# Transformer layer with cross attention, top-k sparse attention and ternary feed-forward

A Trainium2 kernel in raw Bass, and a series of changes to it. Each change is traced through the code, then its result is given.

The kernel projects tokens, runs a cross attention over batch and head groups, a dense attention, a top-6 sparse attention and a feed-forward network with ternary weights. Matrix products run on PE, often with an operand split into a high and a low part, while the vector engine and ScalarE evacuate PSUM and share the splitting, normalising and comparing with gpsimd. The cross attention uses hand-counted semaphores through `wait`; the other stages use `Line`, where `did` raises an engine's own semaphore and returns a mark, and `need` waits for a mark unless that engine has already waited for as high a value. Buffers with two to four slots are reused through marks kept in lists such as `p1_free` and `hs_free`. `ternary_place` gives a raw weight tensor and its ternary form the same bytes, so each quarter is replaced in place.

## The inputs

The reference program's inputs, by name, type and shape:

~~~text
x: float32 [8, 64, 512]
ctx_2048: float32 [8, 1601, 512]
L0_xattn_ln_w: float32 [512]
L0_xattn_ln_b: float32 [512]
L0_xattn_wq: float32 [2048, 512]
L0_xattn_wq_scale: float32 []
L0_xattn_q_in_scale: float32 [512]
L0_xattn_wqx: float32 [2048, 512]
L0_xattn_wqx_scale: float32 []
L0_xattn_qx_in_scale: float32 [512]
L0_xattn_wk: float32 [1024, 512]
L0_xattn_wk_scale: float32 []
L0_xattn_k_in_scale: float32 [512]
L0_xattn_wv: float32 [1024, 512]
L0_xattn_wv_scale: float32 []
L0_xattn_v_in_scale: float32 [512]
L0_xattn_w_kv_x: float32 [2048, 512]
L0_xattn_qln_w: float32 [128]
L0_xattn_qln_b: float32 [128]
L0_xattn_kln_w: float32 [128]
L0_xattn_kln_b: float32 [128]
L0_xattn_qxln_w: float32 [128]
L0_xattn_qxln_b: float32 [128]
L0_xattn_kxln_w: float32 [128]
L0_xattn_kxln_b: float32 [128]
L0_xattn_wproj: float32 [512, 4096]
L0_xattn_proj_w_scale: float32 []
L0_xattn_proj_in_scale: float32 []
L0_xattn_proj_smooth: float32 [4096]
L0_attn_gamma: float32 [512]
L0_attn_beta: float32 [512]
L0_attn_W1: float32 [128, 512]
L0_attn_b1: float32 [128]
L0_attn_W2: float32 [64, 128]
L0_attn_b2: float32 [64]
L0_attn_W3: float32 [1, 64]
L0_attn_b3: float32 [1]
L0_attn_Wqkv: float32 [192, 512]
L0_attn_bqkv: float32 [192]
L0_attn_Wout: float32 [512, 64]
L0_attn_bout: float32 [512]
L0_ffn_w1: float32 [2048, 512]
L0_ffn_b1: float32 [2048]
L0_ffn_w2: float32 [512, 2048]
L0_ffn_b2: float32 [512]
~~~

## The kernel

This version passes the check below. Parts that the changes do not touch are left out, as marked.

~~~python
from contextlib import ExitStack
import concourse.bass as bass
from concourse import mybir
P = 128
F32 = mybir.dt.float32
F32R = mybir.dt.float32r
BF16 = mybir.dt.bfloat16
FP8 = mybir.dt.float8e4
ALU = mybir.AluOpType
ACT = mybir.ActivationFunctionType
AX = mybir.AxisListType
EPS = 1e-5
SCALE = float(P) ** -0.5
ds = bass.ds
def cross_attention(nc, sems, ctx_t, ctx_n, q_dram, row_dram, wk_dram, wv_dram, rstd_dram, out_dram, ident_dram):
    B, SK, E = ctx_n.shape
    KP = ctx_t.shape[3]
    G = q_dram.shape[1]
    C = E // P
    NT = -(-SK // P)
    LAST = SK - (NT - 1) * P
    NG = -(-NT // 4)
    THIRD = KP // 3
    CH = [(0, 402), (402, 400), (802, 400), (1202, 400)]
    T0 = 3 * C
    PIECES = T0 + NT
    RING = 5
    assert KP % 6 == 0 and KP == CH[-1][0] + CH[-1][1] and PIECES % RING == 0 and G % 2 == 0
    NSTEP = B * G
    PE, DVE, ACT_, POOL, SP = nc.tensor, nc.vector, nc.scalar, nc.gpsimd, nc.sync
    with ExitStack() as stack:
        def sb(name, shape, dt=F32):
            return stack.enter_context(nc.sbuf_tensor(name, shape, dt))
        def ps(name, shape):
            return stack.enter_context(nc.psum_tensor(name, shape, F32))
        def sem(name):
            return sems.enter_context(nc.semaphore(name))
# ... lines 38 to 107 left out
        s_carry = {SP: sem("s_carry_sp"), POOL: sem("s_carry_pool"), DVE: sem("s_carry_dve")}
        def wait(eng, s, value):
            if not (isinstance(value, int) and value <= 0):
                eng.wait_ge(s, value)
                if not isinstance(value, int) and eng in (SP, POOL):
                    eng.sem_inc(s_carry[eng], 1)
        def hi_engine(k):
            return ACT_
        def lo_engine(k):
            return DVE
        def upto(engine_of, eng, k):
            return sum(engine_of(i) is eng for i in range(k + 1))
        def wait_split(eng, b, k):
            for who, s in s_lo.items():
                wait(eng, s, b * upto(lo_engine, who, PIECES - 1) + upto(lo_engine, who, k))
        def load_piece(b, k):
            bb, kk = (b, k - RING) if k >= RING else (b - 1, k - RING + PIECES)
            who = lo_engine(kk)
            wait(SP, s_lo[who], bb * upto(lo_engine, who, PIECES - 1) + upto(lo_engine, who, kk))
            if k < T0:
                third, c = divmod(k, C)
                src, dst = ctx_t[b, c, :, third * THIRD:(third + 1) * THIRD], stage[:, k % RING, :]
            else:
                t = k - T0
                rows = P if t < NT - 1 else LAST
                src, dst = ctx_n[b, t * P:t * P + rows, :], stage[0:rows, k % RING, 0:E]
            SP.dma_start(dst, src).then_inc(s_stage[k % RING], 16)
        def load_wk(n, g):
            wait(SP, s_wk, n)
            SP.dma_start(wk_raw[:], wk_dram[:, g, :, :]).then_inc(s_wkin, 16)
        def load_wv(n, g):
            wait(SP, s_wv, n)
            SP.dma_start(wv_raw[:], wv_dram[:, :, g * P:(g + 1) * P]).then_inc(s_wvin, 16)
        def load_q(n, b, g):
            wait(SP, s_q, n - 1)
            wait(SP, s_bias, n - 1)
            SP.dma_start(q_raw[:, g % 2, 0:P], q_dram[b, g, :, :]).then_inc(s_qin[g % 2], 16)
            SP.dma_start(q_raw[:, g % 2, P:P + 1], row_dram[b, g, :].rearrange("(r a) -> r a", a=1)).then_inc(s_qin[g % 2], 16)
        def split_piece(b, k):
# ... lines 147 to 165 left out
            wait(le, s_hi[he], b * upto(hi_engine, he, PIECES - 1) + upto(hi_engine, he, k))
            le.tensor_tensor(lo, src, hi.bitcast(F32), ALU.subtract).then_inc(s_lo[le], 1)
        def split_wk(n, g):
            wait(POOL, s_wkin, 16 * (n + 1))
            wait(POOL, s_kx, 4 * (n - 1))
            POOL.tensor_scalar(wk_hi[:, g % 2, :, :], wk_raw[:], 1.0, None, ALU.mult).then_inc(s_wkh, 1)
            wait(POOL, s_wkh, n + 1)
            POOL.tensor_tensor(wk_lo[:, g % 2, :, :], wk_raw[:], wk_hi[:, g % 2, :, :].bitcast(F32),
                               ALU.subtract).then_inc(s_wk, 1)
        def split_wv(n):
            wait(POOL, s_wvin, 16 * (n + 1))
            wait(POOL, s_o, n)
            POOL.tensor_copy(wv_hi[:], wv_raw[:]).then_inc(s_wvh, 1)
            wait(POOL, s_wvh, n + 1)
            POOL.tensor_tensor(wv_lo[:], wv_raw[:], wv_hi[:].bitcast(F32), ALU.subtract).then_inc(s_wv, 1)
        def split_q(n, b, g):
            nth = b * (G // 2) + g // 2 + 1
            wait(POOL, s_qin[g % 2], 32 * nth)
            wait(POOL, s_sc, 4 * n)
            q = q_raw[:, g % 2, 0:P]
            POOL.tensor_copy(q_hi[:], q).then_inc(s_qh, 1)
            wait(POOL, s_qh, n + 1)
            POOL.tensor_tensor(q_lo[:], q, q_hi[:].bitcast(F32), ALU.subtract).then_inc(s_q, 1)
        def keys(n, b, g, j):
            c0, w = CH[j]
# ... lines 191 to 206 left out
            khi = kx_hi[:, g % 2, c0:c0 + w]
            ACT_.activation(khi, out, ACT.Copy).then_inc(s_kxh, 1)
            wait(ACT_, s_sql, c - 1)
            ACT_.activation(sq[:, c_par(j), 0:w], out, ACT.Square).then_inc(s_sq, 1)
            wait(DVE, s_sq, c + 1)
            DVE.tensor_tensor(kx_lo[:, g % 2, c0:c0 + w], out, khi.bitcast(F32),
                              ALU.subtract).then_inc(s_kxl, 1)
            wait(DVE, s_ssq, c - 1)
            DVE.tensor_copy(sq_hi[:, c_par(j), 0:w], sq[:, c_par(j), 0:w]).then_inc(s_sqh, 1)
            wait(DVE, s_sqh, c + 1)
            DVE.tensor_tensor(sq_lo[:, c_par(j), 0:w], sq[:, c_par(j), 0:w],
                              sq_hi[:, c_par(j), 0:w].bitcast(F32), ALU.subtract).then_inc(s_sql, 1)
        def c_par(j):
            return j % 2
        def key_squares(n, j):
# ... lines 222 to 226 left out
            PE.matmul(ssq_ps[:, 0:w], ones_r[:], sq_lo[:, c_par(j), 0:w],
                      start=False, stop=True).then_inc(s_ssq, 1)
            wait(ACT_, s_ssq, c + 1)
            if j == 0:
                wait(ACT_, s_col, 16 * n)
            ACT_.activation(ssq_row[0:1, c0:c0 + w], ssq_ps[0:1, 0:w], ACT.Copy,
                            scale=1.0 / P).then_inc(s_ssqe, 1)
        def key_rstd(n, b, g):
            wait(ACT_, s_ssqe, 4 * (n + 1))
            wait(ACT_, s_var, n)
            ACT_.dma_start(ssq_col[:], ssq_row[0:1, :]).then_inc(s_col, 16)
            wait(POOL, s_col, 16 * (n + 1))
            wait(POOL, s_pow, n)
            POOL.tensor_scalar(var_col[:], ssq_col[:], EPS, None, ALU.add).then_inc(s_var, 1)
            wait(POOL, s_var, n + 1)
            wait(POOL, s_rst, 16 * n)
            POOL.tensor_tensor(rstd_col[:], var_col[:], minus_half[:], ALU.pow).then_inc(s_pow, 1)
            wait(POOL, s_pow, n + 1)
            POOL.dma_start(rstd_dram[b, g, :].rearrange("(p t) -> p t", p=P), rstd_col[:]).then_inc(s_rst, 16)
        def spread_rstd(n, b, g):
            wait(SP, s_rst, 16 * (n + 1))
            wait(SP, s_ttr, 4 * n)
            SP.dma_start(rstd_bc[:], rstd_dram[b, g, 0:KP].partition_broadcast(P)).then_inc(s_bc, 16)
        def scores(n, g, j):
# ... lines 251 to 258 left out
            PE.matmul(out, q_hi[:], kx_lo[:, g % 2, c0:c0 + w], start=False, stop=False)
            PE.matmul(out, q_lo[:], kx_hi[:, g % 2, c0:c0 + w], start=False, stop=True).then_inc(s_sc, 1)
            v = min(w, SK - c0)
            if j == 0:
# ... lines 263 to 266 left out
            DVE.tensor_tensor_reduce(prob[:, c0:c0 + v], sc_ps[:, c_par(j), 0:v], rstd_bc[:, c0:c0 + v],
                                     1.0, -3.0e38, ALU.mult, ALU.max, chunk_max[:, j:j + 1]).then_inc(s_ttr, 1)
        def softmax_bias(n, g):
            row_term = q_raw[:, g % 2, P:P + 1]
            wait(DVE, s_ttr, 4 * (n + 1))
            wait(DVE, s_q, n + 1)
            DVE.tensor_reduce(row_max[:], chunk_max[:], AX.X, ALU.max).then_inc(s_max, 1)
            wait(DVE, s_max, n + 1)
            DVE.tensor_scalar(neg_bias[:], row_max[:], row_term, -SCALE, ALU.add, ALU.mult).then_inc(s_neg, 1)
            wait(DVE, s_neg, n + 1)
            wait(DVE, s_exp, n)
            DVE.scalar_tensor_tensor(exp_bias[:], row_term, SCALE, neg_bias[:], ALU.mult,
                                     ALU.add).then_inc(s_bias, 1)
        def exponentials(n):
            wait(ACT_, s_bias, n + 1)
            wait(ACT_, s_inv, n)
            ACT_.activation(prob[:, 0:SK], prob[:, 0:SK], ACT.Exp, bias=exp_bias[:, 0:1], scale=SCALE,
                            accum_out=row_sum[:]).then_inc(s_exp, 1)
        def tiles(t):
            return range(4 * t, min(4 * t + 4, NT))
        def prob_t(n, t):
# ... lines 288 to 303 left out
            wait(ACT_, s_u, d - 1)
            ACT_.activation(hi, src, ACT.Copy).then_inc(s_pth, 1)
            wait(DVE, s_pth, d + 1)
            DVE.tensor_tensor(lo, src, hi.bitcast(F32), ALU.subtract).then_inc(s_ptl, 1)
        def values(n, b, g, t):
            d = NG * n + t
# ... lines 310 to 320 left out
        def value_norm(n):
            wait(DVE, s_exp, n + 1)
            wait(DVE, s_ue, n)
            DVE.reciprocal(inv_sum[:], row_sum[:]).then_inc(s_inv, 1)
            wait(ACT_, s_inv, n + 1)
            wait(ACT_, s_u, NG * (n + 1))
            wait(ACT_, s_utr, n)
            ACT_.activation(u_sb[:], u_ps[:], ACT.Copy, scale=inv_sum[:, 0:1]).then_inc(s_ue, 1)
        def value_t(n):
            wait(PE, s_ue, n + 1)
# ... lines 331 to 336 left out
            wait(ACT_, s_o, n)
            ACT_.activation(ut_hi[:], src, ACT.Copy).then_inc(s_uth, 1)
            wait(DVE, s_uth, n + 1)
            DVE.tensor_tensor(ut_lo[:], src, ut_hi[:].bitcast(F32), ALU.subtract).then_inc(s_utl, 1)
        def output(n, b, g):
            wait(PE, s_utl, n + 1)
            wait(PE, s_wv, n + 1)
            wait(PE, s_ptl, NG * n + 4)
            for i in range(C):
                for m, (lhs, rhs) in enumerate(((wv_hi, ut_hi), (wv_hi, ut_lo), (wv_lo, ut_hi))):
                    mm = PE.matmul(t_ps[:, 1, 0:P], lhs[:, i, :], rhs[:, i, :],
                                   start=(i == 0 and m == 0), stop=(i == C - 1 and m == 2))
            mm.then_inc(s_o, 1)
            wait(DVE, s_o, n + 1)
            wait(DVE, s_out[g % 2], 16 * (b * (G // 2) + g // 2))
            DVE.tensor_copy(o_sb[:, g % 2, :], t_ps[:, 1, 0:P]).then_inc(s_oe, 1)
            wait(SP, s_oe, n + 1)
            S = P // 2
            dst = out_dram[16 + 2 * g:18 + 2 * g, :, :].rearrange("h d s -> d h s")[:, :, ds(b * S, S)]
            SP.dma_start(dst, o_sb[:, g % 2, :].rearrange("d (h s) -> d h s", h=2)).then_inc(s_out[g % 2], 16)
        def step(b, g, first=0, last=3):
# ... lines 358 to 374 left out
            left = list(left)
            def refill(place):
                for _ in range(min(at.get(place, 0), len(left))):
                    kk = left.pop(0)
                    split_piece(whose, kk)
                    if kk + RING < PIECES:
                        load_piece(whose, kk + RING)
# ... lines 382 to 453 left out
        for eng in (PE, ACT_, POOL):
            eng.wait_ge(s_const, 4)
        PE.wait_ge(s_ident, 16)
        load_wk(0, 0)
# ... lines 458 to 474 left out
class Line:
    def __init__(self, nc, stack, n_dma=32):
        self.of = {e: stack.enter_context(nc.semaphore(f"line_{n}")) for n, e in
                   (("pe", nc.tensor), ("dve", nc.vector), ("act", nc.scalar), ("pool", nc.gpsimd))}
        self.count = {e: 0 for e in self.of}
        self.dma_sems = [stack.enter_context(nc.semaphore(f"line_dma{i}")) for i in range(n_dma)]
        self.dma_count = [0] * n_dma
        self.n_dma = 0
        self.met = {}
    def did(self, eng, ins):
        self.count[eng] += 1
        ins.then_inc(self.of[eng], 1)
        return self.of[eng], self.count[eng]
    def need(self, eng, *marks):
        for mark in marks:
            if mark is None:
                continue
            s, v = mark
            if self.met.get((eng, s), 0) < v:
                eng.wait_ge(s, v)
                self.met[eng, s] = v
    def dma(self, queue, out, in_, *marks):
        i = self.n_dma % len(self.dma_sems)
        self.n_dma += 1
        s = self.dma_sems[i]
        self.need(queue, *marks)
        if self.dma_count[i]:
            self.need(queue, (s, 16 * self.dma_count[i]))
        self.dma_count[i] += 1
        queue.dma_start(out, in_).then_inc(s, 16)
        return s, 16 * self.dma_count[i]
    def drain(self, *queues):
        for q in queues:
            for s, n in zip(self.dma_sems, self.dma_count):
                if n:
                    self.need(q, (s, 16 * n))
COLS = {}
N_COLS = 0
# ... lines 513 to 518 left out
ROWS = {}
N_ROWS = 0
# ... lines 521 to 524 left out
class Tokens:
    def __init__(self, nc, line, stack, dram, tag):
        self.nc, self.line, self.dram = nc, line, dram
        sb = lambda name, shape, dt=F32: stack.enter_context(nc.sbuf_tensor(f"{name}_{tag}", shape, dt))
        self.cols = sb("cols", [P, N_COLS])
        self.rows = sb("rows", [P, N_ROWS])
        self.ident = sb("ident", [P, P])
        self.const = [line.dma(nc.sync, self.cols[:], dram["cols"]),
                      line.dma(nc.sync, self.rows[:], dram["rows"][0, :].partition_broadcast(P)),
                      line.dma(nc.sync, self.ident[:], dram["ident"])]
        self.minus_half = sb("minus_half_t", [P, 4])
        line.need(nc.gpsimd, line.did(nc.gpsimd, nc.gpsimd.memset(self.minus_half[:], -0.5)))
    def col(self, name, i=0):
        a = COLS[name][0] + i
        return self.cols[:, a:a + 1]
    def row(self, name):
        a, b = ROWS[name]
        return self.rows[:, a:b]
    def layernorm(self, pool, src, dst, mark):
        nc, line = self.nc, self.line
        stats, mv, ve, rstd = pool
        V, G = nc.vector, nc.gpsimd
        line.need(V, mark)
        for t in range(4):
            m = line.did(V, V.bn_stats(stats[:, t, :], src[:, t, :]))
            line.need(V, m)
            m = line.did(V, V.bn_aggr(mv[:, t, :], stats[:, t, :]))
        line.need(G, m)
        m = line.did(G, G.tensor_scalar(ve[:], mv[:, :, 1], EPS, None, ALU.add))
        line.need(G, m)
        m = line.did(G, G.tensor_tensor(rstd[:], ve[:], self.minus_half[:], ALU.pow))
        line.need(V, m)
        for t in range(4):
            m = line.did(V, V.tensor_scalar(dst[:, t, :], src[:, t, :], mv[:, t, 0:1], rstd[:, t:t + 1],
                                            ALU.subtract, ALU.mult))
        return m
    def norm_pool(self, stack, tag):
        sb = lambda name, shape: stack.enter_context(self.nc.sbuf_tensor(f"{name}_{tag}", shape, F32))
        return sb("stats", [P, 4, 6]), sb("mv", [P, 4, 2]), sb("ve", [P, 4]), sb("rstd", [P, 4])
    def to_features(self, src, dst, banks, mark, scale=None, shift=None):
        nc, line = self.nc, self.line
        line.need(nc.tensor, mark, *self.const)
        line.need(nc.scalar, *self.const)
        free = [None] * len(banks)
        for c in range(4):
            bank = banks[c % len(banks)]
            line.need(nc.tensor, free[c % len(banks)])
            for t in range(4):
                ins = nc.tensor.transpose(bank[:, t * P:(t + 1) * P], src[:, t, c * P:(c + 1) * P], self.ident[:])
            m = line.did(nc.tensor, ins)
            line.need(nc.scalar, m)
            if scale is None:
                ins = nc.scalar.activation(dst[:, c, :], bank[:], ACT.Copy)
            else:
                ins = nc.scalar.activation(dst[:, c, :], bank[:], ACT.Identity,
                                           scale=self.col(scale, c), bias=self.col(shift, c))
            m = free[c % len(banks)] = line.did(nc.scalar, ins)
        return m
    def quantize_steps(self, tmp, src, recip, dst, dst_free, *marks):
        nc, line = self.nc, self.line
        V, A = nc.vector, nc.scalar
# ... lines 586 to 605 left out
    def quant_tmp(self, stack, tag):
        sb = lambda name, dt: stack.enter_context(self.nc.sbuf_tensor(f"{name}_{tag}", [P, 4, 512], dt))
        return (sb("t1", F32), sb("t2", BF16), sb("c2", BF16), sb("a8", FP8), sb("h8", FP8), sb("g8", FP8),
                sb("d", BF16))
def project_tokens(nc, line, tk):
    dram = tk.dram
    PE, V, A, G, SP = nc.tensor, nc.vector, nc.scalar, nc.gpsimd, nc.sync
    need, did, dma = line.need, line.did, line.dma
    with ExitStack() as stack:
        sb = lambda name, shape, dt=F32: stack.enter_context(nc.sbuf_tensor(name, shape, dt))
        ps = lambda name, shape: stack.enter_context(nc.psum_tensor(name, shape, F32))
# ... lines 617 to 626 left out
        with ExitStack() as inner:
            x_sb = inner.enter_context(nc.sbuf_tensor("x_a", [P, 4, 512], F32))
            x1 = inner.enter_context(nc.sbuf_tensor("x1_a", [P, 4, 512], F32))
            pool = tk.norm_pool(inner, "a")
            m = dma(SP, x_sb[:], dram["x"].rearrange("(t p) e -> p t e", p=P))
            m = tk.layernorm(pool, x_sb, x1, m)
            m = tk.layernorm(pool, x1, x_sb, m)
# ... lines 634 to 636 left out
            did(V, V.reciprocal(recip[:], tk.cols[:, a:a + 16]))
            for i, s in enumerate(("wq_scale", "wqx_scale", "wk_scale", "wv_scale")):
                m_sc = did(V, V.tensor_scalar(w_sc[:, 4 * i:4 * i + 4], tk.cols[:, a + 4 * i:a + 4 * i + 4],
                                              tk.row(s), None, ALU.mult))
            need(V, m_sc, m_ln)
            need(A, m_sc)
        tmp = tk.quant_tmp(stack, "a")
        w_raw = sb("w_raw", [P, 2, 4, 512])
        w_hi = sb("w_hi", [P, 2, 4, 512], F32R)
        w_lo = sb("w_lo", [P, 2, 4, 512], F32R)
        stats = sb("stats_h", [P, 4, 4, 6])
        mv = sb("mv_h", [P, 4, 4, 2])
        ve = sb("ve_h", [P, 4, 4])
# ... lines 650 to 655 left out
        blocks = ([("wqxT", 1, 4 * i, "qx", i) for i in range(4)] + [("wqT", 0, 4 * i, "q", i) for i in range(4)] +
                  [("wkT", 2, 4 * i, "k", i) for i in range(2)] + [("wvT", 3, 4 * i, "v", i) for i in range(2)])
        used_raw, used_w = [None, None], [None, None]
        mm_free, tr_free = [None] * 4, [None] * 2
        qn_free, st_free = [None] * 4, [None] * 4
        landed = {}
        def load_block(n):
            w, _, _, _, i = blocks[n]
            landed[n] = dma(SP, w_raw[:, n % 2, :, :],
                            dram[w].rearrange("(c p) o -> p c o", p=P)[:, :, 512 * i:512 * i + 512], used_raw[n % 2])
# ... lines 666 to 669 left out
        m_raw = dma(SP, raw.rearrange("p (c o) -> p c o", c=4),
                    dram["wkvxT"].rearrange("(c p) o -> p c o", p=P)[:, :, 0:1024])
        row_free, rows_stored = [None] * 2, []
        quant_of, xq_free, split, at = {}, [None, None], {}, {}
        prev_qx, stored, row_terms = [], [], []
        def quantize(n):
            w, sc, head, kind, blk = blocks[n]
            if sc in quant_of:
                return
            slot = len(quant_of) % 2
            quant_of[sc] = None
            for m in tk.quantize_steps(tmp, lnT, recip[:, 4 * sc:4 * sc + 4], xq[:, slot, :, :], xq_free[slot]):
                quant_of[sc] = (slot, m)
                yield m
        def weights_high(n, c):
            r, sc = n % 2, blocks[n][1]
            need(A, landed[n], used_w[r])
            split[n, c] = did(A, A.activation(w_hi[:, r, c, :], w_raw[:, r, c, :], ACT.Copy,
                                              scale=w_sc[:, 4 * sc + c:4 * sc + c + 1]))
        def weights_low(n, c):
            r, sc = n % 2, blocks[n][1]
            need(V, landed[n], used_w[r], split[n, c])
            split[n] = used_raw[r] = did(V, V.scalar_tensor_tensor(
                w_lo[:, r, c, :], w_raw[:, r, c, :], w_sc[:, 4 * sc + c:4 * sc + c + 1],
                w_hi[:, r, c, :].bitcast(F32), ALU.mult, ALU.subtract))
            if c == 3 and n + 2 < len(blocks):
                load_block(n + 2)
        def product(i):
            n, t = divmod(i, 4)
            w, sc, head, kind, blk = blocks[n]
            r, u, bank = n % 2, i % 4, mm_ps[:, i % 4, :]
            slot, m_xq = quant_of[sc]
            need(PE, split[n], m_xq, mm_free[u])
            for c in range(4):
                for part in (w_hi, w_lo):
# ... lines 705 to 837 left out
        def scores(i):
            t, gh = units[i]
            u, bank = i % 2, mm_ps[:, i % 2, :]
            need(PE, mm_free[u])
            for gi in range(4):
                g = 4 * gh + gi
                for b2 in range(2):
                    tok = slice(t * P + b2 * 64, t * P + b2 * 64 + 64)
                    ins = PE.matmul(bank[:, (2 * gi + b2) * 64:(2 * gi + b2 + 1) * 64], qT[:, g, 2 * t + b2, :],
                                    kT[:, g, tok], start=True, stop=True)
            s_ready[i] = did(PE, ins)
        def less_maximum(i):
            u = i % 2
            s3 = mm_ps[:, u, :].rearrange("p (k j) -> p k j", j=64)
            need(V, s_ready[i], p_free[u])
            need(V, did(V, V.tensor_reduce(mx[:, u, :], s3, AX.X, ALU.max)))
            mm_free[u] = did(V, V.tensor_tensor(prob[:, u, :].rearrange("p (k j) -> p k j", j=64), s3,
                                                mx[:, u, :].unsqueeze(2).broadcast_to([P, 8, 64]), ALU.subtract))
        def exponentials(i):
            u = i % 2
            need(A, mm_free[u])
            p_ready[i] = did(A, A.activation(prob[:, u, :], prob[:, u, :], ACT.Exp, scale=SCALE))
        def normalise_sum(i):
            u = i % 2
            p3 = prob[:, u, :].rearrange("p (k j) -> p k j", j=64)
            need(V, p_ready[i])
            need(V, did(V, V.tensor_reduce(sm[:, u, :], p3, AX.X, ALU.add)))
            need(V, did(V, V.reciprocal(inv[:, u, :], sm[:, u, :])))
            p_ready[i] = did(V, V.tensor_tensor(p3, p3, inv[:, u, :].unsqueeze(2).broadcast_to([P, 8, 64]), ALU.mult))
# ... lines 867 to 907 left out
def project_out(nc, line, tk, x2):
    dram = tk.dram
    PE, V, A, G, SP = nc.tensor, nc.vector, nc.scalar, nc.gpsimd, nc.sync
    need, did, dma = line.need, line.did, line.dma
    with ExitStack() as stack:
        sb = lambda name, shape, dt=F32: stack.enter_context(nc.sbuf_tensor(name, shape, dt))
        acc = stack.enter_context(nc.psum_tensor("acc_ps", [P, 4, 512], F32))
# ... lines 915 to 927 left out
        free, raw_in, w_in, steps = [None] * 2, {}, {}, {}
        def load_heads(n, *marks):
            raw_in[n] = dma(SP, raw[:, n % 2, :, :],
                            dram["cat"][4 * n:4 * n + 4, :, :].rearrange("f d s -> d f s"), *marks)
        def load_weights(n, *marks):
            w_in[n] = dma(SP, w_raw[:, n % 2, :, :],
                          dram["wprojT"][512 * n:512 * n + 512, :].rearrange("(f d) o -> d f o", d=P), *marks)
        def start(n):
            r = n % 2
            steps[n] = tk.quantize_steps(tmp[r], raw[:, r, :, :], recip[:, 4 * n:4 * n + 4], catq[:, r, :, :],
                                         free[r], raw_in[n], m_r)
            m = next(steps[n])
            if n + 2 < 8:
                load_heads(n + 2, m)
# ... lines 942 to 969 left out
def sparse_attention(nc, line, tk, x2, x3, w1_place, landed, mark):
    dram = tk.dram
    PE, V, A, G, SP = nc.tensor, nc.vector, nc.scalar, nc.gpsimd, nc.sync
    need, did, dma = line.need, line.did, line.dma
    BIG = 3.0e38
    TOPK = 6
    with ExitStack() as stack:
        sb = lambda name, shape, dt=F32: stack.enter_context(nc.sbuf_tensor(name, shape, dt))
        ps = lambda name, shape: stack.enter_context(nc.psum_tensor(name, shape, F32))
# ... lines 979 to 1030 left out
        with ExitStack() as inner:
            vx_in = inner.enter_context(nc.sbuf_tensor("y2_d", [P, 4, 8, 2, 64], F32))
# ... lines 1033 to 1048 left out
        for b2 in range(2):
            hr = slice(64 * b2, 64 * b2 + 64)
            did(A, A.activation(qbd[hr, :, b2, :], s_ps[hr, 1, :].rearrange("p (k h s) -> p k h s", h=2, s=64)[:, :, b2, :],
                                ACT.Identity, bias=tk.col("bq")[hr, :]))
            did(A, A.activation(k2[hr, :, :], s_ps[hr, 2, :].rearrange("p (k h s) -> p k h s", h=2, s=64)[:, :, b2, :],
                                ACT.Identity, bias=tk.col("bk")[hr, :]))
            m_qk = did(A, A.activation(w3b[hr, b2:b2 + 1], tk.col("w3")[hr, :], ACT.Copy))
        need(V, m_v)
        need(V, did(V, V.tensor_tensor(v2[:], v_ps[:].rearrange("p (b e) -> p b e", b=8),
                                       tk.row("bv").unsqueeze(1).broadcast_to([P, 8, 64]), ALU.add)))
        m_vb = did(V, V.tensor_tensor(vblk[:].rearrange("p b (k x) -> p (b k) x", x=4),
                                      v2[:].rearrange("p b (k x) -> p (b k) x", x=4),
                                      halfmask[:].unsqueeze(1).broadcast_to([P, P, 4]), ALU.mult))
        sim2 = sb("sim2", [P, 4, 72])
        m_i = did(G, G.memset(sim2[:], -BIG))
        moved = []
        with ExitStack() as inner:
            isb = lambda name, shape: inner.enter_context(nc.sbuf_tensor(name, shape, F32))
            pair1 = isb("pair1", [P, 4, 64, 64])
            pair2 = isb("pair2", [P, 4, 512])
            simx = isb("simx", [2, 2, 1024])
            below = yT[:].rearrange("p c s -> p (c s)")
            m_w1 = m_y2
            p1_free, p2_free, b_free, row_free = [None] * 4, [None] * 4, [None] * 2, [None] * 2
            p2_ready, sx_free = {}, [(), ()]
            need(V, m_h)
            need(G, m_h)
            need(PE, m_qk, m_vb)
            def last_layer(m):
                k, ch = divmod(m, 8)
                bank = (sim_ps, v_ps)[m % 2]
                need(PE, p2_ready[m], row_free[m % 2])
                mark = p2_free[m % 4] = did(PE, PE.matmul(bank[0:2, :], w3b[:], pair2[:, m % 4, :], start=True, stop=True))
                r, h = m // 2 % 2, m % 2
                need(A, mark, *(sx_free[r] if h == 0 else ()))
                mark = row_free[m % 2] = did(A, A.activation(simx[:, r, 512 * h:512 * h + 512], bank[0:2, :],
                                                             ACT.Identity, bias=tk.row("b3")[0:2, :]))
                if h == 1:
                    i0 = 8 * (ch - 1)
                    sx_free[r] = [dma(SP, sim2[64 * b2 + i0:64 * b2 + i0 + 16, k, 0:64],
                                      simx[b2:b2 + 1, r, :].rearrange("o (i j) -> o i j", j=64), mark, m_i)
                                  for b2 in range(2)]
                    moved.extend(sx_free[r])
            for k in range(4):
                m_r = [None] * 2
                for b2 in range(2):
                    b, r = 2 * k + b2, (2 * k + b2) % 4
                    eng = V if b2 == 0 else G
                    need(eng, p1_free[r])
                    hb, hh = hTb[:, b * 64:(b + 1) * 64], hT[:, b * 64:(b + 1) * 64]
                    m = did(eng, eng.tensor_tensor(pair1[:, r, :, :], hb.unsqueeze(2).broadcast_to([P, 64, 64]),
                                                   hh.unsqueeze(1).broadcast_to([P, 64, 64]), ALU.subtract))
                    need(A, m)
                    m_r[b2] = did(A, A.activation(pair1[:, r, :, :], pair1[:, r, :, :], ACT.Relu))
                need(PE, *m_r)
                m_w1 = ternary_quarter(nc, line, w1_place, k, below[:], thr, m_thr, m_w1)
                for ch in range(8):
                    item = 8 * k + ch
                    need(PE, b_free[ch % 2])
                    for b2 in range(2):
                        r = (2 * k + b2) % 4
                        ins = PE.matmul(b_ps[64 * b2:64 * b2 + 64, ch % 2, :], w2[:],
                                        pair1[:, r, 8 * ch:8 * ch + 8, :].rearrange("p i j -> p (i j)"),
                                        start=True, stop=True)
                    m = did(PE, ins)
                    need(V, m, p2_free[item % 4])
                    p2_ready[item] = b_free[ch % 2] = did(V, V.tensor_scalar(
                        pair2[:, item % 4, :], b_ps[:, ch % 2, :], tk.col("b2"), 0.0, ALU.add, ALU.max))
                    if item >= 1:
                        last_layer(item - 1)
                p1_free[(2 * k) % 4] = p1_free[(2 * k + 1) % 4] = m
            last_layer(31)
            for e in (PE, V, A, G):
                need(e, *moved)
        picked = sb("picked", [P, 4, 72])
        mask = sb("mask", [P, 4, 64])
        top = sb("top", [P, 4, 8])
        need(V, did(V, V.tensor_tensor(sim2[:, :, 0:64], sim2[:, :, 0:64],
                                       offdiag[:].unsqueeze(1).broadcast_to([P, 4, 64]), ALU.mult)))
        for k in range(4):
            m = did(V, V.max(top[:, k, :], sim2[:, k, 0:64]))
        need(V, m)
        need(V, did(V, V.memset(top[:, :, TOPK:8], -BIG)))
        for k in range(4):
            m = did(V, V.match_replace(picked[:, k, :], top[:, k, :], sim2[:, k, :], BIG))
        need(V, m)
        m_mask = did(V, V.tensor_scalar(mask[:], picked[:, :, 0:64], BIG, -1.0e30, ALU.not_equal, ALU.mult))
        need(V, m_mask)
        kblk = sb("kblk", [P, 2, 32, 64])
        sc = sb("sc_d", [P, 32, 64])
        prob = sb("prob_d", [P, 2, 32, 64])
        probT = sb("probT_d", [P, 4, 512])
        mx = sb("mx_d", [P, 32])
        sm = sb("sm_d", [P, 32])
        inv = sb("inv_d", [P, 32])
        ao = sb("ao_d", [P, 4, 64])
        aoT = sb("aoT_d", [64, 512])
        need(G, m_qk)
        need(V, m_qk)
        kb_free, pr_free, pr_ready = [None] * 2, [None] * 2, [None] * 2
        ao_free, s_free, sc_free, pt_free, b_free = None, None, None, None, [None] * 2
        def weigh(k):
            nonlocal s_free, sc_free
            r = k % 2
            need(G, kb_free[r])
            m = did(G, G.tensor_tensor(kblk[:, r, :, :], k2[:, k, :].unsqueeze(1).broadcast_to([P, 32, 64]),
                                       blockmask[:].unsqueeze(2).broadcast_to([P, 32, 64]), ALU.mult))
            need(PE, m, s_free)
            for i in range(4):
                ins = PE.matmul(s_ps[:, i, :], qbd[:, k, :, :].rearrange("p b s -> p (b s)"),
                                kblk[:, r, 8 * i:8 * i + 8, :].rearrange("p h s -> p (h s)"), start=True, stop=True)
            m = kb_free[r] = did(PE, ins)
            need(V, m, sc_free)
            s3 = s_ps[:].rearrange("p i (h j) -> p (i h) j", j=64)
            m = s_free = did(V, V.scalar_tensor_tensor(sc[:], s3, 2.0 ** -0.5,
                                                       mask[:, k, :].unsqueeze(1).broadcast_to([P, 32, 64]),
                                                       ALU.mult, ALU.add))
            need(V, m)
            need(V, did(V, V.tensor_reduce(mx[:], sc[:], AX.X, ALU.max)))
            need(V, pr_free[r])
            m = did(V, V.tensor_tensor(prob[:, r, :, :], sc[:], mx[:].unsqueeze(2).broadcast_to([P, 32, 64]),
                                       ALU.subtract))
            sc_free = m
        def exponentials(k):
            r = k % 2
            need(A, sc_free)
            pr_ready[r] = did(A, A.activation(prob[:, r, :, :], prob[:, r, :, :], ACT.Exp))
        def mix(k):
            nonlocal ao_free, pt_free
# ... lines 1178 to 1233 left out
def ternary_place(nc, stack, name, shape):
    with nc.sbuf_tensor(f"{name}_raw", shape, F32) as raw:
        pass
    w = stack.enter_context(nc.sbuf_tensor(name, shape, F32R))
    return raw, w
def load_ternary(line, queue, dram_w, raw, *marks):
    src = dram_w.rearrange("(c p) o -> p c o", p=P)
    n = src.shape[1] // 4
    return [line.dma(queue, raw[:, i * n:i * n + n, :], src[:, i * n:i * n + n, :], *marks)
            for i in range(4)]
def abs_sums(nc, line, raw, landed, junk, sums):
    A = nc.scalar
    flat = raw[:].rearrange("p c o -> p (c o)")
    for i in range(4):
        line.need(A, landed[i])
        m = line.did(A, A.activation(junk[:], flat[:, 2048 * i:2048 * i + 2048], ACT.Abs, accum_out=sums[:, i:i + 1]))
        line.need(A, m)
    return m
def ternary_threshold(nc, line, sums, ones, bank, thr, *marks):
    PE, V = nc.tensor, nc.vector
    need, did = line.need, line.did
    need(V, *marks)
    m = did(V, V.tensor_reduce(sums[:, 4:5], sums[:, 0:4], AX.X, ALU.add))
    need(PE, m)
    m = did(PE, PE.matmul(bank, ones[:], sums[:, 4:5], start=True, stop=True))
    need(V, m)
    need(V, did(V, V.tensor_scalar(thr[:, 0:1], bank, 1.0 / (512 * 2048), 0.7, ALU.mult, ALU.mult)))
    return did(V, V.tensor_scalar(thr[:, 1:2], thr[:, 0:1], -1.0, None, ALU.mult))
def ternary_quarter(nc, line, place, i, below, thr, *marks, on=None):
    V, G = nc.vector, on or nc.gpsimd
    raw, part = (x[:].rearrange("p c o -> p (c o)")[:, 2048 * i:2048 * i + 2048] for x in place)
    line.need(G, *marks)
    line.need(V, *marks)
    m = line.did(G, G.tensor_scalar(below[:], raw, thr[:, 1:2], None, ALU.is_le))
    line.need(V, m)
    return line.did(V, V.scalar_tensor_tensor(part, raw, thr[:, 0:1], below[:], ALU.is_ge, ALU.subtract))
def ternary_ffn(nc, line, tk, x3, w1t, m_w1, mark):
    dram = tk.dram
    PE, V, A, G, SP = nc.tensor, nc.vector, nc.scalar, nc.gpsimd, nc.sync
    need, did, dma = line.need, line.did, line.dma
    RING = 3
    with ExitStack() as stack:
        sb = lambda name, shape, dt=F32: stack.enter_context(nc.sbuf_tensor(name, shape, dt))
        ps = lambda name, shape: stack.enter_context(nc.psum_tensor(name, shape, F32))
# ... lines 1278 to 1282 left out
        below = sb("below_e", [P, 2, 2048])
        junk = sb("junk_e", [P, 2048])
        ones = sb("ones_e", [P, P])
        sums = sb("sums_e", [P, 5])
        thr = sb("thr_e", [P, 2])
        xn = sb("xn_e", [P, 4, 512])
        xT = sb("xT_e", [P, 4, 512])
# ... lines 1290 to 1292 left out
        h_hi = sb("hhi_e", [P, RING, 512], F32R)
        h_lo = sb("hlo_e", [P, RING, 512], F32R)
        pool = tk.norm_pool(stack, "e")
        landed = load_ternary(line, SP, dram["ffn_w2T"], place[0])
        m_1 = did(G, G.memset(ones[:], 1.0))
        m = tk.layernorm(pool, x3, xn, mark)
        m = tk.to_features(xn, xT, [h_ps[:, 0, :], h_ps[:, 1, :]], m)
        need(V, m)
        need(PE, m)
        m = did(V, V.tensor_copy(x_hi[:], xT[:]))
        need(V, m)
        m_x = did(V, V.tensor_tensor(x_lo[:], xT[:], x_hi[:].bitcast(F32), ALU.subtract))
        m_sums = abs_sums(nc, line, place[0], landed, junk, sums)
        need(PE, m_1)
        m_thr = ternary_threshold(nc, line, sums, ones, m_ps[:, 0:1], thr, m_sums)
        need(PE, m_w1, m_x)
        hs_ready, hs_free, hp_free, w_ready, w_below = {}, [None] * RING, [None] * RING, {}, {}
        def hidden(f):
            r = f % RING
            need(PE, hs_free[r])
            for c in range(4):
                for part in (x_hi, x_lo):
                    ins = PE.matmul(h_ps[:, r, :], w1t[:, c, f * P:(f + 1) * P], part[:, c, :],
                                    start=(c == 0 and part is x_hi), stop=(c == 3 and part is x_lo))
            m = did(PE, ins)
            need(A, m, hs_free[r])
            m = did(A, A.activation(h[:, r, :], h_ps[:, r, :], ACT.Gelu, bias=tk.col("ffn_b1", f)))
            need(V, m, hp_free[r])
            m = did(V, V.tensor_copy(h_hi[:, r, :], h[:, r, :]))
            need(V, m)
            hs_ready[f] = hs_free[r] = did(V, V.tensor_tensor(h_lo[:, r, :], h[:, r, :], h_hi[:, r, :].bitcast(F32),
                                                              ALU.subtract))
        def output(f):
            r = f % RING
            need(PE, hs_ready[f], w_ready[f // 4])
            for t in range(4):
                for part in (h_hi, h_lo):
                    ins = PE.matmul(o_ps[:, t, :], part[:, r, t * P:(t + 1) * P], w2t[:, f, :],
                                    start=(f == 0 and part is h_hi), stop=(f == 15 and part is h_lo))
            hp_free[r] = did(PE, ins)
        w_ready[0] = ternary_quarter(nc, line, place, 0, below[:, 0, :], thr, m_thr, on=V)
        hidden(0)
        hidden(1)
        for f in range(16):
            if f % 4 == 0 and f < 12:
                q = f // 4 + 1
                w_ready[q] = ternary_quarter(nc, line, place, q, below[:, q % 2, :], thr, m_thr, w_ready.get(q - 2))
            if f + 2 < 16:
                hidden(f + 2)
            output(f)
        need(G, m_x)
        m1 = did(G, G.tensor_tensor(xn[:], x3[:], tk.row("ffn_b2").unsqueeze(1).broadcast_to([P, 4, 512]), ALU.add))
        need(V, hp_free[15 % RING], m1)
        for t in range(4):
            m = did(V, V.tensor_tensor(xT[:, t, :], o_ps[:, t, :], xn[:, t, :], ALU.add))
            dma(SP, dram["out"][t * P:(t + 1) * P, :], xT[:, t, :], m)
        line.drain(SP)
def build(nc, dram):
    with ExitStack() as stack:
# ... lines 1352 to 1359 left out
        with ExitStack() as keep:
# ... lines 1361 to 1363 left out
            x2 = keep.enter_context(nc.sbuf_tensor("x2", [P, 4, 512], F32))
            x3 = keep.enter_context(nc.sbuf_tensor("x3", [P, 4, 512], F32))
# ... lines 1366 to 1372 left out
def kernel(**inputs):
# ... lines 1374 to 1377 left out
    X, T = "L0_xattn_", "L0_attn_"
    def column(v):
        return v.reshape(-1, P).T
# ... lines 1381 to 1395 left out
    B, SK, E = ctx.shape
    KP = 1602
# ... lines 1398 to 1418 left out
    for name, v in arrays.items():
        v = ins[f"in_{name}"] = np.ascontiguousarray(v)
        dram[name] = nc.dram_tensor(f"in_{name}", v.shape, F32, kind="ExternalInput").ap()
    for name, shape in (("q_cross", (B, 8, P, P)), ("row_cross", (B, 8, P)), ("wk_c", (P, 8, 4, P)),
                        ("rstd", (B, 8, 13 * P)), ("cat", (32, P, 512))):
        dram[name] = nc.dram_tensor(f"scratch_{name}", shape, F32, kind="Internal").ap()
    dram["out"] = nc.dram_tensor("out_dram", (B * 64, E), F32, kind="ExternalOutput").ap()
# ... lines 1426 to 1429 left out
~~~

## The check

Each version is built for the chip and then run in the instruction-level simulator with its race detector on. The run must end, and the outputs must be finite and agree with the reference within bounds. A version can fail by a data race (a PSUM bank conflict among them), a semaphore race, a deadlock, NaN or inf, wrong values, a read of memory that it has not written, or a refusal by the build. The simulator fills memory that was never written with NaN and refuses most reads of bytes that still belong to an earlier tile.

## Change 1, to the kernel above

~~~diff
--- before.py
+++ after.py
@@ -1330,8 +1330,8 @@
                     ins = PE.matmul(o_ps[:, t, :], part[:, r, t * P:(t + 1) * P], w2t[:, f, :],
                                     start=(f == 0 and part is h_hi), stop=(f == 15 and part is h_lo))
             hp_free[r] = did(PE, ins)
-        w_ready[0] = ternary_quarter(nc, line, place, 0, below[:, 0, :], thr, m_thr, on=V)
         hidden(0)
+        w_ready[0] = ternary_quarter(nc, line, place, 0, below[:, 0, :], thr, m_thr)
         hidden(1)
         for f in range(16):
             if f % 4 == 0 and f < 12:
~~~

The change issues the quarter 0 call of ternary_quarter after hidden(0) rather than before it, and runs its is_le comparison on gpsimd instead of the vector engine. Two things are to be checked: whether gpsimd reads raw and thr after they are written and before the vector engine overwrites that quarter, and whether output(0) reads w2t, and quarter 2 rewrites below[:, 0, :], only after w_ready[0].

`abs_sums` makes ScalarE wait for all four `landed` marks and returns its last mark, `m_sums`. `ternary_threshold` makes the vector engine wait for it, writes `thr[:, 0:1]`, waits, writes `thr[:, 1:2]` and returns that mark as `m_thr`. The quarter 0 call passes `m_thr`, so `line.need(G, *marks)` stands in front of the `is_le` compare on gpsimd: the loads of raw and both columns of thr lie behind that wait. raw and part share bytes, and the overwriting `scalar_tensor_tensor` follows `line.need(V, m)`, with m the mark of the compare. The overwrite therefore follows gpsimd's read.

`w_ready[0]` is the mark of that overwrite and is assigned before the loop. output(0) runs `need(PE, hs_ready[f], w_ready[f // 4])`, which selects index 0. Quarter 1 uses `below[:, 1, :]`. At f = 4, q is 2, the slot is 0, and `w_ready.get(q - 2)` gives `w_ready[0]`; gpsimd waits for the reader of that slot before rewriting it. hidden(0) waits for no entry of w_ready, so issuing it first closes no circle.

Verdict: it passes the check.

Result: the version passed the check.

## Change 2, to the kernel above

~~~diff
--- before.py
+++ after.py
@@ -640,6 +640,7 @@
                                               tk.row(s), None, ALU.mult))
             need(V, m_sc, m_ln)
             need(A, m_sc)
+            need(G, m_sc)
         tmp = tk.quant_tmp(stack, "a")
         w_raw = sb("w_raw", [P, 2, 4, 512])
         w_hi = sb("w_hi", [P, 2, 4, 512], F32R)
@@ -683,9 +684,14 @@
                 yield m
         def weights_high(n, c):
             r, sc = n % 2, blocks[n][1]
-            need(A, landed[n], used_w[r])
-            split[n, c] = did(A, A.activation(w_hi[:, r, c, :], w_raw[:, r, c, :], ACT.Copy,
-                                              scale=w_sc[:, 4 * sc + c:4 * sc + c + 1]))
+            e = G if c == 3 else A
+            scale = w_sc[:, 4 * sc + c:4 * sc + c + 1]
+            need(e, landed[n], used_w[r])
+            if e is G:
+                ins = G.tensor_scalar(w_hi[:, r, c, :], w_raw[:, r, c, :], scale, None, ALU.mult)
+            else:
+                ins = A.activation(w_hi[:, r, c, :], w_raw[:, r, c, :], ACT.Copy, scale=scale)
+            split[n, c] = did(e, ins)
         def weights_low(n, c):
             r, sc = n % 2, blocks[n][1]
             need(V, landed[n], used_w[r], split[n, c])
@@ -1060,6 +1066,14 @@
                                       v2[:].rearrange("p b (k x) -> p (b k) x", x=4),
                                       halfmask[:].unsqueeze(1).broadcast_to([P, P, 4]), ALU.mult))
         sim2 = sb("sim2", [P, 4, 72])
+        kblk = sb("kblk", [P, 2, 32, 64])
+        kb_free, kb_ready = [None] * 2, {}
+        need(G, m_qk)
+        def spread_keys(k):
+            need(G, kb_free[k % 2])
+            kb_ready[k] = did(G, G.tensor_tensor(
+                kblk[:, k % 2, :, :], k2[:, k, :].unsqueeze(1).broadcast_to([P, 32, 64]),
+                blockmask[:].unsqueeze(2).broadcast_to([P, 32, 64]), ALU.mult))
         m_i = did(G, G.memset(sim2[:], -BIG))
         moved = []
         with ExitStack() as inner:
@@ -1070,7 +1084,7 @@
             below = yT[:].rearrange("p c s -> p (c s)")
             m_w1 = m_y2
             p1_free, p2_free, b_free, row_free = [None] * 4, [None] * 4, [None] * 2, [None] * 2
-            p2_ready, sx_free = {}, [(), ()]
+            p1_ready, p2_ready, sx_free = {}, {}, [(), ()]
             need(V, m_h)
             need(G, m_h)
             need(PE, m_qk, m_vb)
@@ -1089,22 +1103,23 @@
                                       simx[b2:b2 + 1, r, :].rearrange("o (i j) -> o i j", j=64), mark, m_i)
                                   for b2 in range(2)]
                     moved.extend(sx_free[r])
+            def first_layer(k, q):
+                i0 = 16 * q
+                for b2, eng in enumerate((V, G)):
+                    b, r = 2 * k + b2, (2 * k + b2) % 4
+                    need(eng, p1_free[r])
+                    hb, hh = hTb[:, b * 64 + i0:b * 64 + i0 + 16], hT[:, b * 64:(b + 1) * 64]
+                    part = pair1[:, r, i0:i0 + 16, :]
+                    m = did(eng, eng.tensor_tensor(part, hb.unsqueeze(2).broadcast_to([P, 16, 64]),
+                                                   hh.unsqueeze(1).broadcast_to([P, 16, 64]), ALU.subtract))
+                    need(A, m)
+                    p1_ready[k, q] = did(A, A.activation(part, part, ACT.Relu))
+            for q in range(4):
+                first_layer(0, q)
             for k in range(4):
-                m_r = [None] * 2
-                for b2 in range(2):
-                    b, r = 2 * k + b2, (2 * k + b2) % 4
-                    eng = V if b2 == 0 else G
-                    need(eng, p1_free[r])
-                    hb, hh = hTb[:, b * 64:(b + 1) * 64], hT[:, b * 64:(b + 1) * 64]
-                    m = did(eng, eng.tensor_tensor(pair1[:, r, :, :], hb.unsqueeze(2).broadcast_to([P, 64, 64]),
-                                                   hh.unsqueeze(1).broadcast_to([P, 64, 64]), ALU.subtract))
-                    need(A, m)
-                    m_r[b2] = did(A, A.activation(pair1[:, r, :, :], pair1[:, r, :, :], ACT.Relu))
-                need(PE, *m_r)
-                m_w1 = ternary_quarter(nc, line, w1_place, k, below[:], thr, m_thr, m_w1)
                 for ch in range(8):
                     item = 8 * k + ch
-                    need(PE, b_free[ch % 2])
+                    need(PE, b_free[ch % 2], p1_ready[k, ch // 2])
                     for b2 in range(2):
                         r = (2 * k + b2) % 4
                         ins = PE.matmul(b_ps[64 * b2:64 * b2 + 64, ch % 2, :], w2[:],
@@ -1116,9 +1131,15 @@
                         pair2[:, item % 4, :], b_ps[:, ch % 2, :], tk.col("b2"), 0.0, ALU.add, ALU.max))
                     if item >= 1:
                         last_layer(item - 1)
+                    if ch < 4 and k < 3:
+                        first_layer(k + 1, ch)
+                    if ch == 5:
+                        m_w1 = ternary_quarter(nc, line, w1_place, k, below[:], thr, m_thr, m_w1)
                 p1_free[(2 * k) % 4] = p1_free[(2 * k + 1) % 4] = m
             last_layer(31)
-            for e in (PE, V, A, G):
+            spread_keys(0)
+            spread_keys(1)
+            for e in (V, A, G):
                 need(e, *moved)
         picked = sb("picked", [P, 4, 72])
         mask = sb("mask", [P, 4, 64])
@@ -1134,7 +1155,6 @@
         need(V, m)
         m_mask = did(V, V.tensor_scalar(mask[:], picked[:, :, 0:64], BIG, -1.0e30, ALU.not_equal, ALU.mult))
         need(V, m_mask)
-        kblk = sb("kblk", [P, 2, 32, 64])
         sc = sb("sc_d", [P, 32, 64])
         prob = sb("prob_d", [P, 2, 32, 64])
         probT = sb("probT_d", [P, 4, 512])
@@ -1143,9 +1163,8 @@
         inv = sb("inv_d", [P, 32])
         ao = sb("ao_d", [P, 4, 64])
         aoT = sb("aoT_d", [64, 512])
-        need(G, m_qk)
         need(V, m_qk)
-        kb_free, pr_free, pr_ready = [None] * 2, [None] * 2, [None] * 2
+        pr_free, pr_ready = [None] * 2, [None] * 2
         ao_free, s_free, sc_free, pt_free, b_free = None, None, None, None, [None] * 2
         def weigh(k):
             nonlocal s_free, sc_free
~~~

The change gives gpsimd the c == 3 slice of weights_high, pipelines pair1 by quarters through first_layer, moves kblk earlier with spread_keys, and drops PE from the moved waits. Two things are to be checked: whether every pair1 quarter is complete before its matmuls and rewritten only after the slot's last reader, and whether PE's work in weigh still follows the kblk writes and the moved transfers.

`first_layer(k, q)` writes 16 of 64 rows, the even slot on the vector engine and the odd one on gpsimd, and ScalarE applies Relu in place. `p1_ready[k, q]` is the second Relu's mark, so its count covers both. Chunk ch reads rows 8 * ch to 8 * ch + 7, inside quarter `ch // 2`, and PE waits for that entry. Step k + 1 reuses the slots of step k - 1, whose `p1_free` holds the chunk 7 mark. The first place holds.

After `last_layer(31)`, `spread_keys(0)` and `spread_keys(1)` write both kblk slots on gpsimd. `weigh` still issues its own `G.tensor_tensor(kblk[:, r, :, :], ...)` behind `need(G, kb_free[r])`. For k = 0 that entry is None and `need` skips it. The moved marks stem from work issued before `spread_keys(0)`, so they do not cover it either.

The Trainium skill's "GPSIMD Engine Reference" says completion does not hold back the next Pool instruction, and no semaphore wait orders the two writes of `kblk[:, 0]`. A chip would not be harmed, since each core rewrites its own partitions in order with equal values; the race check still fails.

Verdict: it fails with a data race.

Result: the version failed with a data race.

~~~text
RaceCondition: Single-core race (core 0)
WRITE(kblk) without proper synchronization with prior op WRITE(kblk) which is Pool instruction #717, but this WRITE is only synchronized with Pool instructions through #716.
Prior Instruction I-13355 :  PL TensorTensor out=[dt.float32@kblk_set:[[4096, 128], [1, 2048]]] in=[dt.float32@k2_set:[[256, 128], [0, 32], [1, 64]], dt.float32@blockmask_set:[[32, 128], [1, 32], [0, 64]]] op=AluOpType.mult  update:S[line_pool]++1
Current Instruction I-13442 :  PL TensorTensor wait:S[line_dma19]>=64 out=[dt.float32@kblk_set:[[4096, 128], [1, 2048]]] in=[dt.float32@k2_set:[[256, 128], [0, 32], [1, 64]], dt.float32@blockmask_set:[[32, 128], [1, 32], [0, 64]]] op=AluOpType.mult  update:S[line_pool]++1
~~~

## Change 3, on top of change 1

~~~diff
--- before.py
+++ after.py
@@ -1065,30 +1065,14 @@
         with ExitStack() as inner:
             isb = lambda name, shape: inner.enter_context(nc.sbuf_tensor(name, shape, F32))
             pair1 = isb("pair1", [P, 4, 64, 64])
-            pair2 = isb("pair2", [P, 4, 512])
-            simx = isb("simx", [2, 2, 1024])
+            pair2 = isb("pair2", [P, 2, 64, 64])
+            simx = isb("simx", [64, 512])
             below = yT[:].rearrange("p c s -> p (c s)")
             m_w1 = m_y2
-            p1_free, p2_free, b_free, row_free = [None] * 4, [None] * 4, [None] * 2, [None] * 2
-            p2_ready, sx_free = {}, [(), ()]
+            p1_free, p2_free, b_free = [None] * 4, [None] * 2, [None] * 2
             need(V, m_h)
             need(G, m_h)
-            need(PE, m_qk, m_vb)
-            def last_layer(m):
-                k, ch = divmod(m, 8)
-                bank = (sim_ps, v_ps)[m % 2]
-                need(PE, p2_ready[m], row_free[m % 2])
-                mark = p2_free[m % 4] = did(PE, PE.matmul(bank[0:2, :], w3b[:], pair2[:, m % 4, :], start=True, stop=True))
-                r, h = m // 2 % 2, m % 2
-                need(A, mark, *(sx_free[r] if h == 0 else ()))
-                mark = row_free[m % 2] = did(A, A.activation(simx[:, r, 512 * h:512 * h + 512], bank[0:2, :],
-                                                             ACT.Identity, bias=tk.row("b3")[0:2, :]))
-                if h == 1:
-                    i0 = 8 * (ch - 1)
-                    sx_free[r] = [dma(SP, sim2[64 * b2 + i0:64 * b2 + i0 + 16, k, 0:64],
-                                      simx[b2:b2 + 1, r, :].rearrange("o (i j) -> o i j", j=64), mark, m_i)
-                                  for b2 in range(2)]
-                    moved.extend(sx_free[r])
+            need(PE, m_qk)
             for k in range(4):
                 m_r = [None] * 2
                 for b2 in range(2):
@@ -1111,13 +1095,22 @@
                                         pair1[:, r, 8 * ch:8 * ch + 8, :].rearrange("p i j -> p (i j)"),
                                         start=True, stop=True)
                     m = did(PE, ins)
-                    need(V, m, p2_free[item % 4])
-                    p2_ready[item] = b_free[ch % 2] = did(V, V.tensor_scalar(
-                        pair2[:, item % 4, :], b_ps[:, ch % 2, :], tk.col("b2"), 0.0, ALU.add, ALU.max))
-                    if item >= 1:
-                        last_layer(item - 1)
-                p1_free[(2 * k) % 4] = p1_free[(2 * k + 1) % 4] = m
-            last_layer(31)
+                    need(V, m)
+                    m = b_free[ch % 2] = did(V, V.tensor_scalar(
+                        pair2[:, k % 2, 8 * ch:8 * ch + 8, :].rearrange("p i j -> p (i j)"), b_ps[:, ch % 2, :],
+                        tk.col("b2"), 0.0, ALU.add, ALU.max))
+                p1_free[(2 * k) % 4] = p1_free[(2 * k + 1) % 4] = (line.of[PE], line.count[PE])
+                need(PE, m)
+                for j in range(64):
+                    ins = PE.matmul(sim_ps[0:64, k * P:(k + 1) * P].rearrange("p (b j) -> p j b", b=2)[:, j, :],
+                                    pair2[:, k % 2, :, j], w3b[:], start=True, stop=True)
+                m_sim = p2_free[k % 2] = did(PE, ins)
+            need(V, m_sim)
+            m_s = did(V, V.tensor_scalar(simx[:], sim_ps[0:64, :], tk.row("b3")[0:64, :], None, ALU.add))
+            m_i = did(G, G.memset(sim2[:], -BIG))
+            moved = [dma(SP, sim2[64 * b2:64 * b2 + 64, :, 0:64],
+                         simx[:].rearrange("p (k b j) -> p k b j", k=4, b=2)[:, :, b2, :], m_s, m_i)
+                     for b2 in range(2)]
             for e in (PE, V, A, G):
                 need(e, *moved)
         picked = sb("picked", [P, 4, 72])
@@ -1259,8 +1252,8 @@
     need(V, m)
     need(V, did(V, V.tensor_scalar(thr[:, 0:1], bank, 1.0 / (512 * 2048), 0.7, ALU.mult, ALU.mult)))
     return did(V, V.tensor_scalar(thr[:, 1:2], thr[:, 0:1], -1.0, None, ALU.mult))
-def ternary_quarter(nc, line, place, i, below, thr, *marks, on=None):
-    V, G = nc.vector, on or nc.gpsimd
+def ternary_quarter(nc, line, place, i, below, thr, *marks):
+    V, G = nc.vector, nc.gpsimd
     raw, part = (x[:].rearrange("p c o -> p (c o)")[:, 2048 * i:2048 * i + 2048] for x in place)
     line.need(G, *marks)
     line.need(V, *marks)
@@ -1296,13 +1289,13 @@
         landed = load_ternary(line, SP, dram["ffn_w2T"], place[0])
         m_1 = did(G, G.memset(ones[:], 1.0))
         m = tk.layernorm(pool, x3, xn, mark)
+        m_sums = abs_sums(nc, line, place[0], landed, junk, sums)
         m = tk.to_features(xn, xT, [h_ps[:, 0, :], h_ps[:, 1, :]], m)
         need(V, m)
         need(PE, m)
         m = did(V, V.tensor_copy(x_hi[:], xT[:]))
         need(V, m)
         m_x = did(V, V.tensor_tensor(x_lo[:], xT[:], x_hi[:].bitcast(F32), ALU.subtract))
-        m_sums = abs_sums(nc, line, place[0], landed, junk, sums)
         need(PE, m_1)
         m_thr = ternary_threshold(nc, line, sums, ones, m_ps[:, 0:1], thr, m_sums)
         need(PE, m_w1, m_x)
@@ -1336,7 +1329,7 @@
         for f in range(16):
             if f % 4 == 0 and f < 12:
                 q = f // 4 + 1
-                w_ready[q] = ternary_quarter(nc, line, place, q, below[:, q % 2, :], thr, m_thr, w_ready.get(q - 2))
+                w_ready[q] = ternary_quarter(nc, line, place, q, below[:, q % 2, :], thr, w_ready.get(q - 2))
             if f + 2 < 16:
                 hidden(f + 2)
             output(f)
~~~

The change computes the last layer as 64 small matmuls per k into sim_ps, with a larger pair2, moves abs_sums earlier, and drops m_thr from the later ternary_quarter calls. Two things are to be checked: whether the vector engine rewrites a pair2 slot only after the matmuls that read it two steps earlier, and whether the later quarters read thr only after it is written.

The vector engine writes `pair2[:, k % 2, 8 * ch:8 * ch + 8, :]` behind `need(V, m)`, where m is the mark of that chunk's w2 matmuls. Each step raises PE's semaphore nine times: eight chunks, then once for the 64 matmuls. With p marks before the loop, the 64 matmuls of step 0 end at p + 9, and chunk 0 of step 2 is p + 19. The Trainium skill's "TensorE: Matmul & The Clock Gate" states that matmuls complete in program order, so reaching p + 19 includes p + 9. Slot 1 is alike: its readers end at p + 18, and step 3 first waits for p + 28. In the other direction `need(PE, m)` carries chunk 7's vector mark, past all eight writes.

The quarter 0 call still passes `m_thr` and runs its compare on gpsimd, so gpsimd waits for it there; the vector engine has already waited for a higher count of its own semaphore in hidden(0). Quarters 1, 2 and 3 come later on those same queues, behind those waits. `m_thr` follows both thr writes and, through `m_sums`, all four loads of raw.

Verdict: it passes the check.

Result: the version passed the check.

## Change 4, on top of change 3

~~~diff
--- before.py
+++ after.py
@@ -1060,8 +1060,6 @@
                                       v2[:].rearrange("p b (k x) -> p (b k) x", x=4),
                                       halfmask[:].unsqueeze(1).broadcast_to([P, P, 4]), ALU.mult))
         sim2 = sb("sim2", [P, 4, 72])
-        m_i = did(G, G.memset(sim2[:], -BIG))
-        moved = []
         with ExitStack() as inner:
             isb = lambda name, shape: inner.enter_context(nc.sbuf_tensor(name, shape, F32))
             pair1 = isb("pair1", [P, 4, 64, 64])
@@ -1085,9 +1083,9 @@
                     need(A, m)
                     m_r[b2] = did(A, A.activation(pair1[:, r, :, :], pair1[:, r, :, :], ACT.Relu))
                 need(PE, *m_r)
+                need(V, p2_free[k % 2])
                 m_w1 = ternary_quarter(nc, line, w1_place, k, below[:], thr, m_thr, m_w1)
                 for ch in range(8):
-                    item = 8 * k + ch
                     need(PE, b_free[ch % 2])
                     for b2 in range(2):
                         r = (2 * k + b2) % 4
~~~

The change removes the early memset of sim2 with the first moved list and the unused item, and makes the vector engine wait for p2_free before each ternary_quarter. Two things are to be checked: whether the remaining memset fills sim2 before the moved transfers and every later read, and whether each p2_free wait is met by PE work that needs nothing the vector engine issues later.

After the k loop, `m_i = did(G, G.memset(sim2[:], -BIG))` fills all 72 columns of each of the four rows. Both transfers take `m_s, m_i`, and `dma` makes SP wait for those marks before issuing. They write columns 0 to 63 on partitions 0 to 63 and 64 to 127, leaving columns 64 to 71 at -BIG. `moved` is assigned from those two transfers, and `for e in (PE, V, A, G)` waits for them before the offdiag multiply, `V.max` and `V.match_replace` read sim2. The loop in between writes pair1, pair2 and sim_ps, and then simx is written; none of it reads sim2.

`p2_free` holds None for k = 0 and k = 1, which `need` skips. Each step adds nine PE marks, so with p marks before the loop `p2_free[0]` is p + 9 at k = 2. The vector engine has by then waited for p + 17, chunk 7 of step 1, so `need` emits nothing. At k = 3 the value is p + 18 against p + 26. Whatever vector work those PE marks depend on belongs to their own or earlier steps, so no circle closes.

Verdict: it passes the check.

Result: the version passed the check.

## Change 5, to the kernel above

~~~diff
--- before.py
+++ after.py
@@ -1296,6 +1296,7 @@
         landed = load_ternary(line, SP, dram["ffn_w2T"], place[0])
         m_1 = did(G, G.memset(ones[:], 1.0))
         m = tk.layernorm(pool, x3, xn, mark)
+        m_sums = abs_sums(nc, line, place[0], landed, junk, sums)
         m = tk.to_features(xn, xT, [h_ps[:, 0, :], h_ps[:, 1, :]], m)
         need(V, m)
         need(PE, m)
~~~

The change adds an abs_sums call before to_features and keeps the existing call after x_lo, so the sums are computed twice. Two things are to be checked: whether the second pass's accum_out leaves in sums the totals of one pass alone, and whether the repeated writes of junk and sums are ordered after the first pass and before ternary_threshold reads sums.

`abs_sums` issues four activations of 2048 columns, each with its own `sums[:, i:i + 1]`. The divisor `512 * 2048` equals 128 * 4 * 2048, so each column must hold just its own quarter's total. In `exponentials` the same `row_sum` is the accum_out of every step, and `value_norm` takes its reciprocal as that step's sum alone. accum_out thus replaces its destination. raw is unchanged between the passes, because `ternary_quarter` overwrites it only behind `m_thr`; the second pass writes the same four totals.

Each activation in `abs_sums` is followed by `line.need(A, m)`, so ScalarE has waited for the first pass's last mark before its first evacuation in `to_features`. Counting from a, the first pass ends at a + 4, the four evacuations of `to_features` at a + 8, and the second pass at a + 12. The rewrites of junk and sums therefore follow completed writes. `m_sums` is reassigned to a + 12, and `need(V, *marks)` in `ternary_threshold` waits for that before reducing `sums[:, 0:4]`. The layernorm mark m reaches `to_features` intact, since `abs_sums` keeps its own local m.

Verdict: it passes the check.

Result: the version passed the check.
